# first_pass: store-completion waits on the sync queue, and the vector engine's ordering of per-turn record and attribute staging

A Trainium2 kernel in raw Bass, reviewed for correctness before it was run.

## The reference

~~~python
import numpy as np
import jax
import jax.numpy as jnp
def _softmax(x, axis=-1):
    return jax.nn.softmax(x, axis=axis)
def _gelu(x):
    return jax.nn.gelu(x, approximate=True)
def _silu(x):
    return jax.nn.silu(x)
def _sigmoid(x):
    return jax.nn.sigmoid(x)
def _layernorm(x, axis=-1, eps=1e-05):
    m = jnp.mean(x, axis=axis, keepdims=True)
    v = jnp.var(x, axis=axis, keepdims=True)
    return (x - m) / jnp.sqrt(v + eps)
def _scatter_add(tgt, idx, src, axis=0):
    return tgt.at[idx].add(src)
def _segment_sum(src, seg, n):
    return jax.ops.segment_sum(src, seg, n)
kernel_name = 'mk_gnn_resnorm_d4_gnn_r32_336f22'
def setup_inputs(seed: int=0):
    np.random.seed(seed)
    _w = jnp.asarray
    def _rec_inputs():
        import jax
        import jax.numpy as jnp
        _gk = jax.random.key(seed)
        x = -0.0009044 + 1 * jax.random.normal(jax.random.fold_in(_gk, 1), (3125, 16), jnp.float32)
        _s = jax.random.randint(jax.random.fold_in(_gk, 2), (50000,), 0, 3125, jnp.int32)
        _d = jax.random.randint(jax.random.fold_in(_gk, 3), (50000,), 0, 3125, jnp.int32)
        _loop = jnp.arange(3125, dtype=jnp.int32)
        src = jnp.concatenate([_s, _d, _loop])
        dst = jnp.concatenate([_d, _s, _loop])
        _o = jnp.argsort(dst, stable=True)
        src = src[_o]
        dst = dst[_o]
        edge_attr_4 = 0.000714719 + 1.00021 * jax.random.normal(jax.random.fold_in(_gk, 11), (103125, 4), jnp.float32)
        edge_weight1 = jax.random.uniform(jax.random.fold_in(_gk, 13), (103125, 1), jnp.float32, 0.0, 1)
        node_vec1 = jax.random.uniform(jax.random.fold_in(_gk, 14), (3125, 1), jnp.float32, 0.0, 1)
        return (x, src, dst, edge_attr_4, edge_weight1, node_vec1)
    x, src, dst, edge_attr_4, edge_weight1, node_vec1 = _rec_inputs()
    def _L0_gnn_setup():
        import jax, jax.numpy as jnp
        import numpy as np
        N_NODES = 3125
        N_EDGES = 100000
        D_FEAT = 16
        key = jax.random.key(seed)
        kx, ke = jax.random.split(key)
        x = jax.random.normal(kx, (N_NODES, D_FEAT), dtype=jnp.float32)
        edge_index = jax.random.randint(ke, (2, N_EDGES), 0, N_NODES, dtype=jnp.int64)
        return {'x': x, 'edge_index': edge_index}
    _L0_gnn_all = _L0_gnn_setup()
    _L0_gnn_in = {k: v for k, v in _L0_gnn_all.items() if k in ()}
    del _L0_gnn_all
    def _L1_gnn_setup():
        import jax, jax.numpy as jnp
        import numpy as np
        STALK_DIM = 16
        N_NODES = 50000
        N_EDGES = 12500
        HIDDEN = 64
        key = jax.random.key(seed)
        k1, k2, k3, k4 = jax.random.split(key, 4)
        d = STALK_DIM
        x = jax.random.normal(k1, (N_NODES, d), dtype=jnp.float32)
        edge_index = jax.random.randint(k2, (2, N_EDGES), 0, N_NODES, dtype=jnp.int64)
        W1 = jax.random.normal(k3, (HIDDEN, 2 * d), dtype=jnp.float32) * (1.0 / np.sqrt(2 * d))
        b1 = jnp.zeros((HIDDEN,), dtype=jnp.float32)
        W2 = jax.random.normal(k4, (d, HIDDEN), dtype=jnp.float32) * (1.0 / np.sqrt(HIDDEN))
        b2 = jnp.zeros((d,), dtype=jnp.float32)
        return {'x': x, 'edge_index': edge_index, 'W1': W1, 'b1': b1, 'W2': W2, 'b2': b2}
    _L1_gnn_all = _L1_gnn_setup()
    _L1_gnn_in = {k: v for k, v in _L1_gnn_all.items() if k in ('W1', 'b1', 'W2', 'b2')}
    del _L1_gnn_all
    def _L2_gnn_setup():
        import jax, jax.numpy as jnp
        import numpy as np
        N_NODES = 3125
        N_EDGES = 100000
        FEAT = 16
        def gcn_conv(x, src, dst, W, b):
            n = x.shape[0]
            loop = jnp.arange(n, dtype=src.dtype)
            s = jnp.concatenate([src, loop])
            d = jnp.concatenate([dst, loop])
            deg = jax.ops.segment_sum(jnp.ones_like(d, dtype=x.dtype), d, num_segments=n)
            dinv = jnp.where(deg > 0, jax.lax.rsqrt(deg), 0.0)
            norm = dinv[s] * dinv[d]
            h = x @ W
            msg = h[s] * norm[:, None]
            out = jax.ops.segment_sum(msg, d, num_segments=n)
            return out + b
        key = jax.random.key(seed)
        k1, k2, k3, k4 = jax.random.split(key, 4)
        scale = 1.0 / np.sqrt(FEAT)
        return {'x': jax.random.normal(k1, (N_NODES, FEAT), dtype=jnp.float32), 'edge_index': jax.random.randint(k2, (2, N_EDGES), 0, N_NODES, dtype=jnp.int64) if jax.config.jax_enable_x64 else jax.random.randint(k2, (2, N_EDGES), 0, N_NODES, dtype=jnp.int32), 'W1': jax.random.normal(k3, (FEAT, 16), dtype=jnp.float32) * scale, 'b1': jnp.zeros((16,), dtype=jnp.float32), 'W2': jax.random.normal(k4, (16, FEAT), dtype=jnp.float32) * scale, 'b2': jnp.zeros((FEAT,), dtype=jnp.float32)}
    _L2_gnn_all = _L2_gnn_setup()
    _L2_gnn_in = {k: v for k, v in _L2_gnn_all.items() if k in ('W1', 'b1', 'W2', 'b2')}
    del _L2_gnn_all
    def _L3_gnn_setup():
        import jax, jax.numpy as jnp
        import numpy as np
        N, E = (50000, 25000)
        IN_NF, EDGE_NF, HID, OUT_NF, L = (16, 4, 128, 16, 4)
        def _lin(key, fan_in, fan_out):
            kw, kb = jax.random.split(key)
            bound = 1.0 / np.sqrt(fan_in)
            w = jax.random.uniform(kw, (fan_in, fan_out), jnp.float32, -bound, bound)
            b = jax.random.uniform(kb, (fan_out,), jnp.float32, -bound, bound)
            return (w, b)
        key = jax.random.key(seed)
        ks = jax.random.split(key, 16)
        h = jax.random.normal(ks[0], (N, IN_NF), jnp.float32)
        edge_index = jax.random.randint(ks[1], (2, E), 0, N, jnp.int32)
        edge_attr = jax.random.normal(ks[2], (E, EDGE_NF), jnp.float32)
        node_mask = jnp.ones((N, 1), jnp.float32)
        edge_mask = jnp.ones((E, 1), jnp.float32)
        emb_w, emb_b = _lin(ks[3], IN_NF, HID)
        out_w, out_b = _lin(ks[4], HID, OUT_NF)
        e1 = [_lin(jax.random.fold_in(ks[5], i), 2 * HID + EDGE_NF, HID) for i in range(L)]
        e2 = [_lin(jax.random.fold_in(ks[6], i), HID, HID) for i in range(L)]
        n1 = [_lin(jax.random.fold_in(ks[7], i), 2 * HID, HID) for i in range(L)]
        n2 = [_lin(jax.random.fold_in(ks[8], i), HID, HID) for i in range(L)]
        stk = lambda ps, j: jnp.stack([p[j] for p in ps])
        return {'h': h, 'edge_index': edge_index, 'edge_attr': edge_attr, 'node_mask': node_mask, 'edge_mask': edge_mask, 'emb_w': emb_w, 'emb_b': emb_b, 'edge_w1': stk(e1, 0), 'edge_b1': stk(e1, 1), 'edge_w2': stk(e2, 0), 'edge_b2': stk(e2, 1), 'node_w1': stk(n1, 0), 'node_b1': stk(n1, 1), 'node_w2': stk(n2, 0), 'node_b2': stk(n2, 1), 'out_w': out_w, 'out_b': out_b}
    _L3_gnn_all = _L3_gnn_setup()
    _L3_gnn_in = {k: v for k, v in _L3_gnn_all.items() if k in ('emb_w', 'emb_b', 'edge_w1', 'edge_b1', 'edge_w2', 'edge_b2', 'node_w1', 'node_b1', 'node_w2', 'node_b2', 'out_w', 'out_b')}
    del _L3_gnn_all
    return {'x': x, 'src': src, 'dst': dst, 'edge_attr_4': edge_attr_4, 'edge_weight1': edge_weight1, 'node_vec1': node_vec1, 'L1_gnn_W1': _L1_gnn_in['W1'], 'L1_gnn_b1': _L1_gnn_in['b1'], 'L1_gnn_W2': _L1_gnn_in['W2'], 'L1_gnn_b2': _L1_gnn_in['b2'], 'L2_gnn_W1': _L2_gnn_in['W1'], 'L2_gnn_b1': _L2_gnn_in['b1'], 'L2_gnn_W2': _L2_gnn_in['W2'], 'L2_gnn_b2': _L2_gnn_in['b2'], 'L3_gnn_emb_w': _L3_gnn_in['emb_w'], 'L3_gnn_emb_b': _L3_gnn_in['emb_b'], 'L3_gnn_edge_w1': _L3_gnn_in['edge_w1'], 'L3_gnn_edge_b1': _L3_gnn_in['edge_b1'], 'L3_gnn_edge_w2': _L3_gnn_in['edge_w2'], 'L3_gnn_edge_b2': _L3_gnn_in['edge_b2'], 'L3_gnn_node_w1': _L3_gnn_in['node_w1'], 'L3_gnn_node_b1': _L3_gnn_in['node_b1'], 'L3_gnn_node_w2': _L3_gnn_in['node_w2'], 'L3_gnn_node_b2': _L3_gnn_in['node_b2'], 'L3_gnn_out_w': _L3_gnn_in['out_w'], 'L3_gnn_out_b': _L3_gnn_in['out_b']}
def reference(x, src, dst, edge_attr_4, edge_weight1, node_vec1, L1_gnn_W1, L1_gnn_b1, L1_gnn_W2, L1_gnn_b2, L2_gnn_W1, L2_gnn_b1, L2_gnn_W2, L2_gnn_b2, L3_gnn_emb_w, L3_gnn_emb_b, L3_gnn_edge_w1, L3_gnn_edge_b1, L3_gnn_edge_w2, L3_gnn_edge_b2, L3_gnn_node_w1, L3_gnn_node_b1, L3_gnn_node_w2, L3_gnn_node_b2, L3_gnn_out_w, L3_gnn_out_b):
    import jax
    import jax.numpy as jnp
    def _L0_gnn_ref(x, edge_index):
        import jax, jax.numpy as jnp
        import numpy as np
        N_NODES = 3125
        N_EDGES = 100000
        D_FEAT = 16
        row = edge_index[0]
        col = edge_index[1]
        msg = jnp.take(x, col, axis=0)
        tmp = jnp.take(msg, col, axis=0)
        out = jax.ops.segment_sum(tmp, row, num_segments=x.shape[0])
        return out
    def _L1_gnn_ref(x, edge_index, W1, b1, W2, b2):
        import jax, jax.numpy as jnp
        import numpy as np
        STALK_DIM = 16
        N_NODES = 50000
        N_EDGES = 12500
        HIDDEN = 64
        d = x.shape[1]
        n = x.shape[0]
        src, dst = (edge_index[0], edge_index[1])
        xs, xd = (x[src], x[dst])
        def reflection(a, b):
            h = jax.nn.relu(jnp.concatenate([a, b], axis=1) @ W1.T + b1)
            return h @ W2.T + b2
        def householder(v):
            vn = v / jnp.maximum(jnp.linalg.norm(v, axis=1, keepdims=True), 1e-12)
            return jnp.eye(d, dtype=v.dtype)[None] - 2.0 * vn[:, :, None] * vn[:, None, :]
        F_s = householder(reflection(xs, xd))
        F_d = householder(reflection(xd, xs))
        L_sd = -jnp.einsum('eki,ekj->eij', F_s, F_d)
        ones_e = jnp.ones(src.shape[0], dtype=x.dtype)
        deg = jnp.zeros(n, dtype=x.dtype).at[src].add(ones_e).at[dst].add(ones_e)
        deg_inv_sqrt = 1.0 / jnp.sqrt(jnp.maximum(deg, 1e-05))
        coef = deg_inv_sqrt[src] * deg_inv_sqrt[dst]
        msg_s = coef[:, None] * jnp.einsum('eij,ej->ei', L_sd, xd)
        msg_d = coef[:, None] * jnp.einsum('eji,ej->ei', L_sd, xs)
        out = x - jnp.zeros_like(x).at[src].add(msg_s) - jnp.zeros_like(x).at[dst].add(msg_d)
        return jax.nn.relu(out)
    def _L2_gnn_ref(x, edge_index, W1, b1, W2, b2):
        import jax, jax.numpy as jnp
        import numpy as np
        N_NODES = 3125
        N_EDGES = 100000
        FEAT = 16
        def gcn_conv(x, src, dst, W, b):
            n = x.shape[0]
            loop = jnp.arange(n, dtype=src.dtype)
            s = jnp.concatenate([src, loop])
            d = jnp.concatenate([dst, loop])
            deg = jax.ops.segment_sum(jnp.ones_like(d, dtype=x.dtype), d, num_segments=n)
            dinv = jnp.where(deg > 0, jax.lax.rsqrt(deg), 0.0)
            norm = dinv[s] * dinv[d]
            h = x @ W
            msg = h[s] * norm[:, None]
            out = jax.ops.segment_sum(msg, d, num_segments=n)
            return out + b
        src, dst = (edge_index[0], edge_index[1])
        h = gcn_conv(x, src, dst, W1, b1)
        h = jax.nn.relu(h)
        out = gcn_conv(h, src, dst, W2, b2)
        return out
    def _L3_gnn_ref(h, edge_index, edge_attr, node_mask, edge_mask, emb_w, emb_b, edge_w1, edge_b1, edge_w2, edge_b2, node_w1, node_b1, node_w2, node_b2, out_w, out_b):
        import jax, jax.numpy as jnp
        import numpy as np
        N, E = (50000, 25000)
        IN_NF, EDGE_NF, HID, OUT_NF, L = (16, 4, 128, 16, 4)
        def _lin(key, fan_in, fan_out):
            kw, kb = jax.random.split(key)
            bound = 1.0 / np.sqrt(fan_in)
            w = jax.random.uniform(kw, (fan_in, fan_out), jnp.float32, -bound, bound)
            b = jax.random.uniform(kb, (fan_out,), jnp.float32, -bound, bound)
            return (w, b)
        row, col = (edge_index[0], edge_index[1])
        n = h.shape[0]
        h = h @ emb_w + emb_b
        for i in range(L):
            ef = jnp.concatenate([h[row], h[col], edge_attr], axis=1)
            ef = jax.nn.silu(ef @ edge_w1[i] + edge_b1[i])
            ef = jax.nn.silu(ef @ edge_w2[i] + edge_b2[i])
            ef = ef * edge_mask
            agg = jax.ops.segment_sum(ef, row, num_segments=n)
            nf = jnp.concatenate([h, agg], axis=1)
            nf = jax.nn.silu(nf @ node_w1[i] + node_b1[i])
            nf = nf @ node_w2[i] + node_b2[i]
            h = (h + nf) * node_mask
        out = (h @ out_w + out_b) * node_mask
        return out
    edge_index = jnp.stack([src, dst])
    x = _layernorm(x + _L0_gnn_ref(x, edge_index), axis=-1)
    x = _layernorm(x + _L1_gnn_ref(x, edge_index, L1_gnn_W1, L1_gnn_b1, L1_gnn_W2, L1_gnn_b2), axis=-1)
    x = _layernorm(x + _L2_gnn_ref(x, edge_index, L2_gnn_W1, L2_gnn_b1, L2_gnn_W2, L2_gnn_b2), axis=-1)
    x = _layernorm(x + _L3_gnn_ref(x, edge_index, edge_attr_4, node_vec1, edge_weight1, L3_gnn_emb_w, L3_gnn_emb_b, L3_gnn_edge_w1, L3_gnn_edge_b1, L3_gnn_edge_w2, L3_gnn_edge_b2, L3_gnn_node_w1, L3_gnn_node_b1, L3_gnn_node_w2, L3_gnn_node_b2, L3_gnn_out_w, L3_gnn_out_b), axis=-1)
    return x
_drawn_inputs = setup_inputs
def setup_inputs(seed=0):
    import zlib
    import numpy as np
    out = dict(_drawn_inputs(seed))
    spreads = {'L1_gnn_b1': (0.0, 0.701),
     'L1_gnn_b2': (0.0, 0.506),
     'L2_gnn_b1': (0.0, 0.1),
     'L2_gnn_b2': (0.0, 0.1)}
    factors = {'edge_attr_4': 8.0,
     'edge_weight1': 8.0,
     'L3_gnn_edge_b1': 8.0,
     'L3_gnn_edge_b2': 3.019,
     'L3_gnn_node_b1': 8.0,
     'L3_gnn_node_b2': 2.903,
     'L3_gnn_out_b': 6.313}
    for name, (base, spread) in spreads.items():
        noise = np.random.default_rng([zlib.crc32(name.encode()), seed]).standard_normal(out[name].shape)
        drawn = base * np.exp(spread * noise) if base else spread * noise
        out[name] = jnp.asarray(drawn.astype(out[name].dtype))
    for name, factor in factors.items():
        out[name] = (out[name] * factor).astype(out[name].dtype)
    return out
~~~

## The kernel before

This version passed the check below.

Parts that the change does not touch are left out, as marked.

~~~python
import math
from contextlib import ExitStack
import numpy as np
import concourse.bass as bass
from concourse import mybir
F32 = mybir.dt.float32
BF16 = mybir.dt.bfloat16
I32 = mybir.dt.int32
ALU = mybir.AluOpType
ACT = mybir.ActivationFunctionType
AX = mybir.AxisListType.X
P = 128
N = 3125
E = 103125
F = 16
HID = 128
LAYERS = 4
EA = 4
R1 = 64
BN = 125
BLOCKS = N // BN
COLS = -(-E // P)
LASTROW = E - (P - 1) * COLS
SUBS = 2
TILE = SUBS * P
GROUP = 4
NS = GROUP * SUBS
TURNS = -(-((E + BLOCKS * (TILE - 1)) // TILE) // GROUP)
TILES = TURNS * GROUP
NSUB = TILES * SUBS
ROWC = NSUB + 1
PADSRC = 4000
SC_HALF = 13
SC_TURNS = COLS // (2 * SC_HALF)
W_DST, W_REL, W_VALID, W_EW, W_ATTR, W_DLO, W_DHI, PW = 0, 1, 2, 3, 4, 8, 9, 10
AP9 = 9 * EA
T1W = 2 * R1 + F + 1
EPS_LN = 1e-5
# ... lines 39 to 82 left out
def gather_turn(nc, gp, m, i, idx, rows, table, gathered, rows_used, idx_ready, tiles_before=0, turns_before=0):
    gp.wait_ge(rows_used, tiles_before + (i * GROUP + GROUP))
    gp.sem_inc(m.pool_steps, 1)
    nc.gpsimd.tensor_copy(idx[:, :], (m.meta[:, i * NS:(i + 1) * NS, W_DST] if isinstance(i, int) else
                                      m.meta[:, bass.ds(i * NS, NS), W_DST]).bitcast(I32)).then_inc(idx_ready, 1)
    gp.wait_ge(idx_ready, turns_before + (i + 1))
# ... lines 89 to 92 left out
def one_hots(nc, m, rec, src=None, dst_low=None, dst_high=None):
    for s in range(SUBS):
        if src is not None:
            last = nc.vector.tensor_scalar(src[:, s, :], m.iota[:, 0:BN], rec[:, s, W_REL:W_REL + 1],
                                           rec[:, s, W_VALID:W_VALID + 1], ALU.is_equal, ALU.mult)
        if dst_low is not None:
            last = nc.vector.tensor_scalar(dst_low[:, s, :], m.iota[:, 0:BN], rec[:, s, W_DLO:W_DLO + 1], None,
                                           ALU.is_equal)
        if dst_high is not None:
            last = nc.vector.tensor_scalar(dst_high[:, s, :], m.iota[:, 0:BLOCKS], rec[:, s, W_DHI:W_DHI + 1],
                                           rec[:, s, W_VALID:W_VALID + 1], ALU.is_equal, ALU.mult)
# ... lines 104 to 118 left out
def sb(nc, ctx, name, shape, dt=F32):
    return ctx.enter_context(nc.sbuf_tensor(f"{ctx.name}_{name}", shape, dt))
def bank(nc, ctx, name):
    return ctx.enter_context(nc.psum_tensor(f"{ctx.name}_{name}", [P, 512], F32))
def sems(nc, ctx, names):
    own = [ctx.enter_context(nc.semaphore(f"{ctx.name}_{n}")) for n in names.split()]
# ... lines 125 to 131 left out
def pool_dma_sems(nc, ctx, names):
    return tuple(nc.alloc_semaphore(f"{ctx.name}_{n}") for n in names.split())
def sort_edges(nc, m, src, dst, edge_attr, edge_w):
    NBK = BLOCKS + 1
    with Stage("sort_edges") as ctx:
# ... lines 137 to 205 left out
                                    base=3 * EA - 1, pattern=[[3 * EA, 3]],
                                    channel_multiplier=-1).then_inc(const_ready, 1)
            gp.wait_ge(zeroed, 16 * PW)
            with gp.Fori(0, SC_TURNS) as i:
                for h in range(2):
                    gp.wait_ge(copied, i * 2 + (h + 1))
                    gp.sem_inc(m.pool_steps, 1)
                    for j in range(SC_HALF):
                        gp.indirect_dma_start(m.slots, bass.IndirectOffsetOnAxis(ap=row_buf[:, h, j:j + 1], axis=0),
                                              rec_buf[:, h, j, :], None).then_inc(scattered[h], 16)
        @block.tensor
        def _(pe):
            pe.wait_ge(const_ready, 3)
            pe.wait_ge(counted, 1)
            nc.tensor.matmul(ps[:, 0:NBK], tri[:, :], cnt[:, :], start=True, stop=True)
            nc.tensor.matmul(ps[:, 64:64 + NBK], ones[:, :], cnt[:, :], start=True, stop=True).then_inc(summed, 1)
        @block.scalar
        def _(act):
            act.wait_ge(placed, 1)
            for h in range(2):
                c = h * SC_HALF
                nc.scalar.copy(rec_buf[:, h, :, :], rec[:, c:c + SC_HALF, :])
                nc.scalar.copy(row_buf[:, h, :], row[:, c:c + SC_HALF]).then_inc(copied, 1)
            with act.Fori(1, SC_TURNS) as i:
                for h in range(2):
                    act.wait_ge(scattered[h], i * (16 * SC_HALF))
                    c = i * (2 * SC_HALF) + h * SC_HALF
                    nc.scalar.copy(rec_buf[:, h, :, :], rec[:, bass.ds(c, SC_HALF), :])
                    nc.scalar.copy(row_buf[:, h, :], row[:, bass.ds(c, SC_HALF)]).then_inc(copied, 1)
        @block.vector
        def _(dve):
            link = Links(dve, dve_step)
            link(nc.vector.memset(raw[:, 0, :], PADSRC))
            link(nc.vector.memset(raw[:, 1, :], 0))
            link(nc.vector.memset(raw_w[:, :], 0.0))
            link(nc.vector.memset(raw_a[:, :], 0.0))
            nc.vector.memset(zrow[:, :], 0.0).then_inc(filled, 1)
            dve.wait_ge(loaded_src, 32)
            link(nc.vector.tensor_copy(srcf[:, :], raw[:, 0, :]))
            link(nc.vector.memset(place[:, :], 0.0))
            for b in range(NBK):
                link(nc.vector.tensor_scalar(above[:, :], srcf[:, :], float(BN * (b + 1)), None, ALU.is_ge))
                if b < BLOCKS:
                    link(nc.vector.scalar_tensor_tensor(mask[:, :], srcf[:, :], float(BN * b), above[:, :],
                                                        ALU.is_ge, ALU.subtract))
                else:
                    link(nc.vector.tensor_scalar(mask[:, :], srcf[:, :], float(BN * b), None, ALU.is_ge))
                link(nc.vector.tensor_tensor_scan(csum[:, :], mask[:, :], mask[:, :], 0.0, ALU.add, ALU.max))
                nc.vector.tensor_copy(cnt[:, b:b + 1], csum[:, COLS - 1:COLS])
                link(nc.vector.tensor_tensor(above[:, :], csum[:, :], mask[:, :], ALU.mult))
                link(nc.vector.tensor_tensor(place[:, :], place[:, :], above[:, :], ALU.add))
            nc.vector.tensor_scalar(place[:, :], place[:, :], -1.0, None, ALU.add).then_inc(counted, 1)
            dve.wait_ge(summed, 1)
            dve.wait_ge(const_ready, 3)
            tiles, start, base, step = (small[:, k, :] for k in range(4))
            link(nc.vector.tensor_scalar(tot_i[:, :], ps[:, 64:64 + NBK], float(TILE - 1), None, ALU.add))
            link(nc.vector.tensor_scalar(tot_i[:, :], tot_i[:, :], int(math.log2(TILE)), None,
                                         ALU.logical_shift_right))
            link(nc.vector.tensor_copy(tiles, tot_i[:, :]))
            link(nc.vector.memset(base, 0.0))
            link(nc.vector.tensor_tensor_scan(start, tiles, base, 0.0, ALU.add, ALU.add))
            link(nc.vector.tensor_tensor(start, start, tiles, ALU.subtract))
            link(nc.vector.memset(start[:, BLOCKS:NBK], float(TILES)))
            link(nc.vector.scalar_tensor_tensor(base, start, float(TILE), ps[:, 0:NBK], ALU.mult, ALU.add))
            link(nc.vector.tensor_copy(step[:, 0:1], base[:, 0:1]))
            link(nc.vector.tensor_tensor(step[:, 1:NBK], base[:, 1:NBK], base[:, 0:NBK - 1], ALU.subtract))
            link(nc.vector.tensor_scalar(place[:, :], place[:, :], step[:, 0:1], None, ALU.add))
            for b in range(1, NBK):
                link(nc.vector.tensor_scalar(above[:, :], srcf[:, :], float(BN * b), step[:, b:b + 1],
                                             ALU.is_ge, ALU.mult))
                link(nc.vector.tensor_tensor(place[:, :], place[:, :], above[:, :], ALU.add))
            link(nc.vector.tensor_copy(row[:, :], place[:, :]))
            link(nc.vector.tensor_scalar(hi_i[:, :], row[:, :], int(math.log2(P)), None, ALU.logical_shift_right))
            link(nc.vector.tensor_scalar(lo_i[:, :], row[:, :], P - 1, None, ALU.bitwise_and))
            link(nc.vector.scalar_tensor_tensor(row[:, :], lo_i[:, :], float(ROWC), hi_i[:, :], ALU.mult, ALU.add))
            for a, (w_lo, w_hi, idx, sem) in enumerate(((W_REL, None, 0, None), (W_DLO, W_DHI, 1, loaded_dst))):
                f = srcf if a == 0 else dstf
                if a == 1:
                    dve.wait_ge(loaded_dst, 32)
                    link(nc.vector.tensor_copy(dstf[:, :], raw[:, 1, :]))
                link(nc.vector.tensor_scalar(mask[:, :], f[:, :], float(BN), None, ALU.is_ge))
                for b in range(2, BLOCKS):
                    link(nc.vector.scalar_tensor_tensor(mask[:, :], f[:, :], float(BN * b), mask[:, :],
                                                        ALU.is_ge, ALU.add))
                link(nc.vector.scalar_tensor_tensor(rec[:, :, w_lo], mask[:, :], -float(BN), f[:, :],
                                                    ALU.mult, ALU.add))
                if w_hi is not None:
                    link(nc.vector.tensor_copy(rec[:, :, w_hi], mask[:, :]))
            link(nc.vector.tensor_copy(rec[:, :, W_DST].bitcast(I32), raw[:, 1, :]))
            link(nc.vector.tensor_scalar(rec[:, :, W_VALID], srcf[:, :], float(N), None, ALU.is_lt))
            dve.wait_ge(loaded_w, 32)
            link(nc.vector.tensor_copy(rec[:, :, W_EW], raw_w[:, :]))
            dve.wait_ge(loaded_attr, 32)
            nc.vector.tensor_copy(rec[:, :, W_ATTR:W_ATTR + EA],
                                  raw_a[:, :].rearrange("p (j a) -> p j a", a=EA)).then_inc(placed, 1)
            link(nc.vector.tensor_copy(m.iota[:, :], m.iota_i[:, :]))
            link(nc.vector.tensor_copy(tidx[:, :], m.iota_t[:, :]))
            link(nc.vector.tensor_scalar(tblk[:, :], tidx[:, :], start[0:1, 1:2], None, ALU.is_ge))
            for b in range(2, BLOCKS):
                link(nc.vector.scalar_tensor_tensor(tblk[:, :], tidx[:, :], start[0:1, b:b + 1], tblk[:, :],
                                                    ALU.is_ge, ALU.add))
            link(nc.vector.tensor_copy(m.tile_block[:, :], tblk[:, :]))
            link(nc.vector.memset(m.ones3[:, :], 1.0))
def first_pass(nc, m, x, dst):
    with Stage("first_pass") as ctx:
        yidx = sb(nc, ctx, "y_index", [BN, BLOCKS], I32)
        ynode = sb(nc, ctx, "y_node", [BN, BLOCKS, F + 1])
        idx = [sb(nc, ctx, f"index_buf{b}", [P, NS], I32) for b in range(2)]
        yg = [sb(nc, ctx, f"y_gathered{b}", [P, NS, F + 1]) for b in range(2)]
        rec = sb(nc, ctx, "turn_records", [P, NS, PW])
        parts = sb(nc, ctx, "attr_parts", [P, NS, 3, 3, EA])
        a_hi = sb(nc, ctx, "attr_hi", [P, NS, EA], BF16)
        a_mid = sb(nc, ctx, "attr_mid", [P, NS, EA], BF16)
        a_lo = sb(nc, ctx, "attr_lo", [P, NS, EA], BF16)
        a_rest = sb(nc, ctx, "attr_rest", [P, NS, EA])
        oh = sb(nc, ctx, "one_hot_src", [P, NS, BN])
        dlo = sb(nc, ctx, "one_hot_dst_low", [P, NS, BN], BF16)
        dhi = sb(nc, ctx, "one_hot_dst_high", [P, NS, BLOCKS], BF16)
        ohT_sb = sb(nc, ctx, "one_hot_srcT", [BN, GROUP * TILE], BF16)
        atT_sb = sb(nc, ctx, "attr_partsT", [AP9, GROUP * TILE], BF16)
        zero = sb(nc, ctx, "zeros", [P, BLOCKS * (F + 1)], BF16)
        psT = [bank(nc, ctx, f"one_hot_T_psum{k}") for k in range(2)]
        psA = [bank(nc, ctx, f"attr_T_psum{k}") for k in range(2)]
        psY = bank(nc, ctx, "sum_psum")
        psD = bank(nc, ctx, "degree_psum")
        (yidx_in, y_out, idx_ready, tile_ready, attr_ready, transposed, copied,
         summed, stored0, stored1, half_free, dve_step, ones_set, deg_done, gates) = sems(
            nc, ctx, "yidx_in y_out idx_ready tile_ready attr_ready transposed "
            "copiedT summed stored0 stored1 half_free pass_step ones_set deg_done gates")
        y_in, = pool_dma_sems(nc, ctx, "y_in")
        gathered = (pool_dma_sems(nc, ctx, "gathered00 gathered01 gathered02 gathered03"),
                    pool_dma_sems(nc, ctx, "gathered10 gathered11 gathered12 gathered13"))
        stored = (stored0, stored1)
        block = ctx.enter_context(nc.Block())
        @block.sync
        def _(sp):
            sp.dma_start(yidx[:, :], dst[0:N].rearrange("(p b) -> p b", p=BN)).then_inc(yidx_in, 16)
            sp.dma_start(m.x[:, :, :], x.rearrange("(b p) f -> p b f", p=BN)).then_inc(m.x_in, 16)
            sp.wait_ge(y_in, 16 * BLOCKS)
            sp.wait_ge(ones_set, 1)
            sp.dma_start(m.ytab.rearrange("(p b) f -> p b f", p=BN), ynode[:, :, :]).then_inc(y_out, 16)
            sp.sem_inc(half_free, 2)
            with sp.Fori(0, TURNS) as i:
                for h in range(2):
                    sp.wait_ge(copied, i * GROUP + (2 * h + 2 + 2))
                    cols = slice(h * 2 * TILE, (h + 1) * 2 * TILE)
                    sp.dma_start(m.ohT[bass.ds(i, 1), :, cols].rearrange("o p c -> (o p) c"),
                                 ohT_sb[:, cols]).then_inc(stored[h], 16)
                    sp.dma_start(m.atT[bass.ds(i, 1), :, cols].rearrange("o p c -> (o p) c"),
                                 atT_sb[:, cols]).then_inc(stored[h], 16)
                for h in range(2):
                    sp.wait_ge(stored[h], i * 32 + 32)
                    sp.sem_inc(half_free, 1)
        @block.gpsimd
        def _(gp):
            gp.wait_ge(yidx_in, 16)
            gp.wait_ge(ones_set, 1)
            for b in range(BLOCKS):
                gp.indirect_dma_start(ynode[:, b, 0:F], None, x,
                                      bass.IndirectOffsetOnAxis(ap=yidx[:, b:b + 1], axis=0)).then_inc(y_in, 16)
            gp.wait_ge(y_out, 16)
            def turn(i, b):
                gather_turn(nc, gp, m, i, idx[b], yg[b], m.ytab, gathered[b], summed, idx_ready)
            turn(0, 0)
            with gp.Fori(0, TURNS // 2) as k:
                turn(k * 2 + 1, 1)
                turn(k * 2 + 2, 0)
        @block.vector
        def _(dve):
            link = Links(dve, dve_step)
            nc.vector.memset(ynode[:, :, F:F + 1], 1.0).then_inc(ones_set, 1)
            link(nc.vector.memset(zero[:, :], 0.0))
            PER, first = 5, link.n
            def records(i):
                link.base, link.n = i * PER + first, 0
                dve.wait_ge(transposed, i * GROUP + 1)
                link(nc.vector.tensor_copy(rec[:, :, :], m.meta[:, i * NS:(i + 1) * NS, :] if isinstance(i, int)
                                           else m.meta[:, bass.ds(i * NS, NS), :]))
                split3(nc, link, (a_hi[:, :, :], a_mid[:, :, :], a_lo[:, :, :]), rec[:, :, W_ATTR:W_ATTR + EA],
                       a_rest[:, :, :])
                for k, part in enumerate((a_hi, a_mid, a_lo)):
                    last = nc.vector.tensor_copy(parts[:, :, :, k, :],
                                                 part[:, :, :].unsqueeze(2).to_broadcast([P, NS, 3, EA]))
                last.then_inc(attr_ready, 1)
                assert link.n == PER
            def build(i, u):
                dve.wait_ge(summed, i * GROUP + (u + 1 + GROUP))
                tile = slice(u * SUBS, (u + 1) * SUBS)
                one_hots(nc, m, rec[:, tile, :], oh[:, tile, :], dlo[:, tile, :], dhi[:, tile, :]).then_inc(tile_ready, 1)
            def turn(i):
                records(i)
                for u in range(GROUP):
                    build(i, u)
            turn(0)
            with dve.Fori(1, TURNS) as i:
                turn(i)
            link.base, link.n = first + PER * TURNS, 0
            dve.wait_ge(deg_done, 1)
            link(nc.vector.tensor_copy(m.deg_dst[:, :], psD[0:BN, 0:BLOCKS]))
            link(nc.vector.tensor_copy(m.acc[:, :, :], psY[0:BN, 0:BLOCKS * (F + 1)].rearrange("p (b f) -> p b f", b=BLOCKS)))
        @block.tensor
        def _(pe):
            pe.sem_inc(summed, 2 * GROUP)
            pe.sem_inc(transposed, 1)
            pe.wait_ge(dve_step, 1)
            regs = [pe.alloc_register(f"first_pass_block_of_tile{u}") for u in range(GROUP)]
            by_block = psY[0:BN, 0:BLOCKS * (F + 1)].rearrange("p (b f) -> p b f", b=BLOCKS)
            nc.tensor.matmul(psY[0:BN, 0:BLOCKS * (F + 1)], zero[:, 0:BN], zero[:, :], start=True, stop=False,
                             skip_group_check=True)
            nc.tensor.matmul(psD[0:BN, 0:BLOCKS], zero[:, 0:BN], zero[:, 0:BLOCKS], start=True, stop=False,
                             skip_group_check=True)
            def turn(i, b, n):
                blk = blocks_of(pe, m, i, regs)
                pe.wait_ge(attr_ready, i + 1)
                for u in range(GROUP):
                    pe.wait_ge(tile_ready, i * GROUP + (u + 1))
                    pe.wait_ge(copied, i * GROUP + (u + 1))
                    for s in range(SUBS):
                        nc.tensor.transpose(psT[u % 2][0:BN, s * P:(s + 1) * P], oh[:, u * SUBS + s, :], m.ident[:, :])
                    for s in range(SUBS):
                        last = nc.tensor.transpose(psA[u % 2][0:AP9, s * P:(s + 1) * P],
                                                   parts[:, u * SUBS + s, :, :, :].rearrange("p l k a -> p (l k a)"),
                                                   m.ident[:, :])
                    last.then_inc(transposed, 1)
                    for s in range(SUBS):
                        nc.tensor.matmul(psD[0:BN, 0:BLOCKS], dlo[:, u * SUBS + s, :], dhi[:, u * SUBS + s, :],
                                         start=False, stop=False, skip_group_check=True)
                    pe.wait_ge(gathered[b][u], n * 32 + 32)
                    for s in range(SUBS):
                        last = nc.tensor.matmul(flat(by_block[:, bass.ds(blk[u], 1), :]), oh[:, u * SUBS + s, :],
                                                yg[b][:, u * SUBS + s, :], start=False, stop=False, skip_group_check=True)
                    last.then_inc(summed, 1)
            turn(0, 0, 0)
            with pe.Fori(0, TURNS // 2) as k:
                turn(k * 2 + 1, 1, k)
                turn(k * 2 + 2, 0, k + 1)
            nc.tensor.matmul(psY[0:BN, 0:BLOCKS * (F + 1)], zero[:, 0:BN], zero[:, :], start=False, stop=True,
                             skip_group_check=True)
            nc.tensor.matmul(psD[0:BN, 0:BLOCKS], zero[:, 0:BN], zero[:, 0:BLOCKS], start=False, stop=True,
                             skip_group_check=True).then_inc(deg_done, 1)
        @block.scalar
        def _(act):
            act.sem_inc(copied, 2)
            with act.Fori(0, TURNS) as i:
                for u in range(GROUP):
                    if u % 2 == 0:
                        act.wait_ge(half_free, i * 2 + (u // 2 + 1))
                    act.wait_ge(transposed, i * GROUP + (u + 2))
                    nc.scalar.copy(ohT_sb[:, u * TILE:(u + 1) * TILE], psT[u % 2][0:BN, 0:TILE])
                    nc.scalar.copy(atT_sb[:, u * TILE:(u + 1) * TILE], psA[u % 2][0:AP9, 0:TILE]).then_inc(copied, 1)
def norm_steps(nc, dve, link, m, x, sq, st, var_ready, root_ready):
    for _ in layer_norm(nc, link, x, x, sq, st):
        dve.sem_inc(var_ready, 1)
        dve.wait_ge(root_ready, 1)
def root(nc, act, st, var_ready, root_ready):
    act.wait_ge(var_ready, 1)
    nc.scalar.activation(st, st, ACT.Sqrt).then_inc(root_ready, 1)
def transpose_nodes(nc, pe, m, xo, width, banks, xT, transposed, copied):
    for k in range(-(-BLOCKS // 4)):
        if k >= 2:
            pe.wait_ge(copied, k - 1)
        for b in range(4 * k, min(4 * k + 4, BLOCKS)):
            last = nc.tensor.transpose(banks[k % 2][0:width, (b - 4 * k) * BN:(b - 4 * k + 1) * BN], xo[:, b, :],
                                       m.ident[0:BN, 0:BN])
        last.then_inc(transposed, 1)
def copy_transposed(nc, act, width, banks, xT, transposed, copied):
    for k in range(-(-BLOCKS // 4)):
        act.wait_ge(transposed, k + 1)
        n = min(4 * k + 4, BLOCKS) - 4 * k
        nc.scalar.copy(xT[0:width, 4 * k * BN:(4 * k + n) * BN], banks[k % 2][0:width, 0:n * BN]).then_inc(copied, 1)
def nodes_before_l1(nc, m, w):
    with Stage("nodes_before_l1") as ctx:
        sq = sb(nc, ctx, "squares", [BN, BLOCKS, F])
        st = sb(nc, ctx, "row_stats", [BN, 3, BLOCKS])
        deg = sb(nc, ctx, "degree", [BN, BLOCKS])
        xo = sb(nc, ctx, "x_and_one", [BN, BLOCKS, F + 1])
        xT = sb(nc, ctx, "xT", [F + 1, N])
        w1_sb = sb(nc, ctx, "w1_both", [F + 1, 4, R1])
        to_src = sb(nc, ctx, "rows_of_src", [BN, BLOCKS, T1W])
        to_dst = sb(nc, ctx, "rows_of_dst", [BN, BLOCKS, T1W])
        pT = [bank(nc, ctx, f"xT_psum{k}") for k in range(2)]
        pW = [bank(nc, ctx, f"project_psum{k}") for k in range(2)]
        (var_ready, root_ready, step, w_zero, w_in, bd_zero, bd_in, b2_in, x_ready, transposed, copied, projected, drained,
         deg_ready, deg_root, tab_ready, tab_out) = sems(
            nc, ctx, "var_ready root_ready norm_step w_zero w_in bd_zero bd_in b2_in x_ready xT_psum_ready xT_ready "
            "projected drained deg_ready deg_root table_ready table_out")
        block = ctx.enter_context(nc.Block())
        @block.sync
        def _(sp):
            sp.wait_ge(w_zero, 1)
            w1, b1, w2, b2 = w["L1_gnn_W1"], w["L1_gnn_b1"], w["L1_gnn_W2"], w["L1_gnn_b2"]
            with nc.allow_non_contiguous_dma(reason="a small weight, transposed"):
                for k, part in enumerate((0, 1, 1, 0)):
                    sp.dma_start(w1_sb[0:F, k, :], w1[:, part * F:(part + 1) * F].rearrange("h f -> f h")).then_inc(w_in, 16)
                for k in (0, 3):
                    sp.dma_start(w1_sb[F:F + 1, k, :], b1.rearrange("(o h) -> o h", o=1)).then_inc(w_in, 16)
                for k in range(2):
                    sp.dma_start(m.w2_pair[k * R1:(k + 1) * R1, k * F:(k + 1) * F],
                                 w2.rearrange("f h -> h f")).then_inc(bd_in, 16)
            for r in range(3):
                for k in range(2):
                    sp.dma_start(m.b2_rows[r:r + 1, k * F:(k + 1) * F],
                                 b2.rearrange("(o f) -> o f", o=1)).then_inc(b2_in, 16)
            sp.wait_ge(tab_ready, 1)
            sp.dma_start(m.tab1.rearrange("(b p) f -> p b f", p=BN), to_dst[:, :, :]).then_inc(tab_out, 16)
            sp.wait_ge(tab_out, 16)
        @block.gpsimd
        def _(gp):
            nc.gpsimd.memset(w1_sb[:, :, :], 0.0)
            nc.gpsimd.memset(m.w2_pair[:, :], 0.0).then_inc(w_zero, 1)
        @block.vector
        def _(dve):
            link = Links(dve, step)
            dve.wait_ge(m.x_in, 16)
            link(nc.vector.tensor_tensor(m.x[:, :, :], m.x[:, :, :], m.acc[:, :, 0:F], ALU.add))
            norm_steps(nc, dve, link, m, m.x[:, :, :], sq[:, :, :], st, var_ready, root_ready)
            link(nc.vector.memset(xo[:, :, :], 1.0))
            nc.vector.tensor_copy(xo[:, :, 0:F], m.x[:, :, :]).then_inc(x_ready, 1)
            link(nc.vector.tensor_tensor(deg[:, :], m.acc[:, :, F], m.deg_dst[:, :], ALU.add))
            nc.vector.tensor_scalar(deg[:, :], deg[:, :], 1e-5, None, ALU.max).then_inc(deg_ready, 1)
            dve.wait_ge(deg_root, 1)
            dve.wait_ge(x_ready, 1)
            link(nc.vector.reciprocal(deg[:, :], deg[:, :]))
            for t in (to_src, to_dst):
                nc.vector.tensor_copy(t[:, :, 2 * R1:2 * R1 + F], m.x[:, :, :])
                nc.vector.tensor_copy(t[:, :, 2 * R1 + F], deg[:, :])
            for b in range(BLOCKS):
                dve.wait_ge(projected, b + 1)
                nc.vector.tensor_copy(to_src[:, b, 0:2 * R1], pW[b % 2][0:BN, 0:2 * R1])
                ins = nc.vector.tensor_copy(to_dst[:, b, 0:2 * R1], pW[b % 2][0:BN, 2 * R1:4 * R1])
                ins.then_inc(drained, 1)
# ... lines 537 to 561 left out
def sheaf_edges(nc, m):
    PAIR, HALF = [P, NS, 2, F], NS // 2
    with Stage("sheaf_edges") as ctx:
# ... lines 565 to 590 left out
        (idx_ready, chunk0, chunk1, z_done, z_ready, hid_ready, hid_used, half_in, turn_in, x_in,
         math_done, math_step, tile_ready, summed, zeroed, d_done, act_step, low_ready) = sems(
            nc, ctx, "idx_ready chunk_in0 chunk_in1 z_done z_ready hid_ready hid_used "
            "half_in turn_in x_dst_in math_done math_step tile_ready summed zeroed d_done act_step low_ready")
        gathered = pool_dma_sems(nc, ctx, "gathered0 gathered1 gathered2 gathered3")
        chunk_in = (chunk0, chunk1)
# ... lines 597 to 606 left out
        def _(pe):
# ... lines 608 to 644 left out
            def sums(i, u, blk):
                pe.wait_ge(tile_ready, i * GROUP + (u + 1))
                pe.wait_ge(low_ready, i * GROUP + (u + 1))
                for s in range(u * SUBS, (u + 1) * SUBS):
# ... lines 649 to 654 left out
            def turn(i, summing):
                if summing is not None:
                    sum_blk = blocks_of(pe, m, summing, sum_regs)
                    sums(summing, 0, sum_blk[0])
# ... lines 659 to 661 left out
                for u in range(GROUP):
                    if u == 2:
                        pe.wait_ge(turn_in, i + 1)
                    hidden(i, u, blk[u])
                    if summing is not None and u == 0:
                        sums(summing, 2, sum_blk[2])
                    if u:
                        reflectors(i, u - 1)
                if summing is not None:
                    sums(summing, 3, sum_blk[3])
                reflectors(i, GROUP - 1)
# ... lines 673 to 686 left out
        def _(act):
# ... lines 688 to 691 left out
            def lows(i):
                nc.scalar.copy(low[:, :], m.meta[:, i * NS:(i + 1) * NS, W_DLO] if isinstance(i, int)
                               else m.meta[:, bass.ds(i * NS, NS), W_DLO]).then_inc(act_step, 1)
                act.wait_ge(act_step, i * (1 + GROUP) + 1)
# ... lines 696 to 703 left out
            def turn(i, before):
                if before is not None:
                    lows(before)
                for u in range(GROUP):
# ... lines 708 to 714 left out
                    nc.scalar.copy(x_dst[:, tile, :], rows[:, tile, 2 * R1:T1W]).then_inc(x_in, 1)
                    if before is not None:
                        one_hot_low(before, u)
                act.wait_ge(math_done, i + 1)
# ... lines 719 to 734 left out
        def _(dve):
# ... lines 736 to 743 left out
            def reflect(i):
# ... lines 745 to 764 left out
                dve.sem_inc(math_done, 1)
                link(V.tensor_copy(rec[:, :, :], m.meta[:, i * NS:(i + 1) * NS, :] if isinstance(i, int)
                                   else m.meta[:, bass.ds(i * NS, NS), :]))
                link(tt(dhi[:, :, :], m.iota[:, 0:BLOCKS].unsqueeze(1).to_broadcast([P, NS, BLOCKS]),
                        rec[:, :, W_DHI].unsqueeze(2).to_broadcast([P, NS, BLOCKS]), ALU.is_equal))
            def build(i, u):
# ... lines 771 to 774 left out
                for s in range(u * SUBS, (u + 1) * SUBS):
                    last = tt(wide[:, s, :, :], dhi[:, s, :].unsqueeze(2).to_broadcast([P, BLOCKS, F]),
                              msg[:, s, 1, :].unsqueeze(1).to_broadcast([P, BLOCKS, F]), ALU.mult)
                last.then_inc(tile_ready, 1)
            def turn(i):
                link.base, link.n = i * PER + first, 0
# ... lines 781 to 791 left out
def load_chunks(nc, sp, m, ohT, chunk_in, used, atT=None):
    with sp.Fori(0, TURNS) as i:
        for h in range(2):
            sp.wait_ge(used, i * GROUP + (2 * h + 2))
            cols = slice(h * 2 * TILE, (h + 1) * 2 * TILE)
            sp.dma_start(ohT[:, cols], m.ohT[bass.ds(i, 1), :, cols].rearrange("o p c -> (o p) c")).then_inc(chunk_in[h], 16)
            if atT is not None:
                sp.dma_start(atT[:, cols],
                             m.atT[bass.ds(i, 1), :, cols].rearrange("o p c -> (o p) c")).then_inc(chunk_in[h], 16)
# ... lines 801 to 856 left out
def conv_edges(nc, m, name, b_dram, out, last_conv):
    with Stage(name) as ctx:
# ... lines 859 to 929 left out
        def _(dve):
# ... lines 931 to 954 left out
            link(nc.vector.tensor_tensor(out[:, :, :], out[:, :, :], bias[:, :].unsqueeze(1).to_broadcast(full), ALU.add))
            if not last_conv:
                link(nc.vector.tensor_scalar(out[:, :, :], out[:, :, :], 0.0, None, ALU.max))
CHUNK = 500
CHUNKS = [(c, min(CHUNK, N - c)) for c in range(0, N, CHUNK)]
def embed(nc, m, w):
    with Stage("embed") as ctx:
# ... lines 962 to 965 left out
        pH = [bank(nc, ctx, f"h_psum{k}") for k in range(2)]
        w_in, transposed, copied, projected, stored = sems(nc, ctx, "w_in xT_psum_ready xT_ready projected stored")
        block = ctx.enter_context(nc.Block())
        @block.sync
# ... lines 970 to 974 left out
        def _(pe):
# ... lines 976 to 978 left out
            for k, (c, n) in enumerate(CHUNKS):
                if k >= 2:
                    pe.wait_ge(stored, k - 1)
                nc.tensor.matmul(pH[k % 2][:, 0:n], wt[:, :], xT[:, c:c + n], start=True, stop=True).then_inc(projected, 1)
        @block.scalar
# ... lines 984 to 986 left out
        def _(dve):
            for k, (c, n) in enumerate(CHUNKS):
                dve.wait_ge(projected, k + 1)
                nc.vector.tensor_scalar(m.h[:, c:c + n], pH[k % 2][:, 0:n], bt[:, 0:1], None, ALU.add).then_inc(stored, 1)
def egnn_layers(nc, m, w):
    W_DMAS = 6 + 9 + 3
    with Stage("egnn") as ctx:
# ... lines 994 to 1026 left out
        NC = len(CHUNKS)
        USES = ((TURNS + 1) // 2, TURNS // 2)
# ... lines 1029 to 1035 left out
        def pipeline(eng, steps):
            def turn(i, b, n):
                for u in range(GROUP):
                    for lag, f in enumerate(steps):
                        if lag == 0:
                            f(i, u, b, n)
                        elif u >= lag:
                            f(i, u - lag)
                        elif not isinstance(i, int):
                            f(i - 1, u - lag + GROUP)
            in_turn(eng, turn)
# ... lines 1047 to 1190 left out
        def _(dve):
# ... lines 1192 to 1195 left out
            LAYER_STEPS = 14 + 4 * BLOCKS + NC + TURNS
            with dve.Fori(0, LAYERS) as l:
# ... lines 1198 to 1209 left out
                def build(i, u, b, n):
                    t = l * TILES + i * GROUP
                    if u == 0:
                        ins = nc.vector.tensor_copy(rec[:, :, :], m.meta[:, i * NS:(i + 1) * NS, :] if isinstance(i, int)
                                                    else m.meta[:, bass.ds(i * NS, NS), :])
                        ins.then_inc(step, 1)
# ... lines 1216 to 1282 left out
def program(nc, t, out):
    m = Mem()
    m.nc = nc
    with Stage("kept") as ctx:
# ... lines 1287 to 1297 left out
        m.x_in = ctx.enter_context(nc.semaphore("x_in"))
# ... lines 1299 to 1309 left out
        m.tab3 = nc.dram_tensor("egnn_table_of_dst", (N, HID), F32).ap()
        m.tab1 = nc.dram_tensor("sheaf_table_of_dst", (N, T1W), F32).ap()
        m.pool_steps = ctx.enter_context(nc.semaphore("pool_steps"))
        m.slots = nc.dram_tensor("slot_table", (P * ROWC, PW), F32).ap()
        m.ytab = nc.dram_tensor("y_table", (N, F + 1), F32).ap()
        m.ohT = nc.dram_tensor("one_hot_src_T", (TURNS, BN, GROUP * TILE), BF16).ap()
        m.atT = nc.dram_tensor("attr_parts_T", (TURNS, AP9, GROUP * TILE), BF16).ap()
# ... lines 1317 to 1329 left out
def kernel(**inputs):
# ... lines 1331 to 1334 left out
    for name, a in inputs.items():
        a = np.ascontiguousarray(a)
        arrays["in_" + name] = a
        t[name] = nc.dram_tensor("in_" + name, a.shape, mybir.dt.from_np(a.dtype), kind="ExternalInput").ap()
    out = nc.dram_tensor("out_x", (N, F), F32, kind="ExternalOutput").ap()
# ... lines 1340 to 1342 left out
~~~

## The change

The vector engine should begin copying the next turn's records and splitting the edge attributes while the tensor engine is still transposing the previous turn. The wait on `transposed` therefore moves down to the write of `parts`, the only staging buffer that the tensor engine reads. The reuse of `rec` and the three bf16 parts is guarded by waits on the vector engine's own `tile_ready` and `attr_ready`. On the sync queue, the completion wait and release of the first half are written next to the issue of the second half's stores.

~~~diff
--- before.py
+++ after.py
@@ -352,11 +352,13 @@
                     sp.dma_start(m.ohT[bass.ds(i, 1), :, cols].rearrange("o p c -> (o p) c"),
                                  ohT_sb[:, cols]).then_inc(stored[h], 16)
                     sp.dma_start(m.atT[bass.ds(i, 1), :, cols].rearrange("o p c -> (o p) c"),
                                  atT_sb[:, cols]).then_inc(stored[h], 16)
-                for h in range(2):
-                    sp.wait_ge(stored[h], i * 32 + 32)
-                    sp.sem_inc(half_free, 1)
+                    if h == 1:
+                        sp.wait_ge(stored[0], i * 32 + 32)
+                        sp.sem_inc(half_free, 1)
+                sp.wait_ge(stored[1], i * 32 + 32)
+                sp.sem_inc(half_free, 1)
         @block.gpsimd
         def _(gp):
             gp.wait_ge(yidx_in, 16)
             gp.wait_ge(ones_set, 1)
@@ -377,13 +379,16 @@
             link(nc.vector.memset(zero[:, :], 0.0))
             PER, first = 5, link.n
             def records(i):
                 link.base, link.n = i * PER + first, 0
-                dve.wait_ge(transposed, i * GROUP + 1)
+                if not isinstance(i, int):
+                    dve.wait_ge(tile_ready, i * GROUP)
+                    dve.wait_ge(attr_ready, i * 1)
                 link(nc.vector.tensor_copy(rec[:, :, :], m.meta[:, i * NS:(i + 1) * NS, :] if isinstance(i, int)
                                            else m.meta[:, bass.ds(i * NS, NS), :]))
                 split3(nc, link, (a_hi[:, :, :], a_mid[:, :, :], a_lo[:, :, :]), rec[:, :, W_ATTR:W_ATTR + EA],
                        a_rest[:, :, :])
+                dve.wait_ge(transposed, i * GROUP + 1)
                 for k, part in enumerate((a_hi, a_mid, a_lo)):
                     last = nc.vector.tensor_copy(parts[:, :, :, k, :],
                                                  part[:, :, :].unsqueeze(2).to_broadcast([P, NS, 3, EA]))
                 last.then_inc(attr_ready, 1)
~~~

## The check

The check is the build for the chip, then a run in the instruction-level simulator with its race detector on. The run must end, and the outputs must be finite and agree with the reference within bounds. The ways it can end:

A. it passes
B. a data race: two accesses to the same memory (SBUF, PSUM or DRAM) that nothing orders, a PSUM bank conflict among them
C. a semaphore race: a wait that different increments can meet, or an increment or clear that is not ordered with a wait and can change what the wait sees
D. deadlock or hang: instructions wait on each other for ever, whether the build finds the cycle, the simulator stops, or the run times out
E. NaN or inf turns up in an output or on the way
F. wrong values: finite, but they differ from the reference by more than the check allows
G. a read of memory that was never written or still holds another tile's data, or an access out of bounds
H. the build refuses the kernel: no space, an operand or instruction that the hardware rules do not allow, or a check of the builder such as low-precision accumulation
I. the chip stops the program with an error

## The review, before the run

**Sync queue.** The old trip issued half 0's stores, then half 1's, then waited for `stored[0]`, incremented, waited for `stored[1]` and incremented. In the new text `if h == 1:` comes after both `dma_start` calls of half 1, and the last wait follows the loop. The emitted instruction order is the same. `half_free` starts at 2 and gains 2 per trip. The scalar engine waits for `i * 2 + (u // 2 + 1)`, so trip 1 needs 3 and then 4, which are the releases of halves 0 and 1 of trip 0. `stored[h]` gains 32 per trip against `i * 32 + 32`. Nothing changes here.

**`parts`.** The vector engine writes it and tensor-engine transposes read it. `transposed` starts at 1 and gains one per tile, so `transposed >= i * GROUP + 1` means every transpose of turns 0 to i-1 has completed. The wait now sits directly before the three copies into `parts`, and nothing earlier in `records` writes that buffer. Turn 0 needs 1, supplied by the unconditional `pe.sem_inc(transposed, 1)`.

**`rec`, the place that deserves the least trust.** It is overwritten before the `transposed` wait, so it has lost its old guard. Its readers are `one_hots` and `split3`, both on the vector engine; the tensor engine reads `oh`, `dlo`, `dhi`, `parts` and `yg`, but not `rec`. Program order alone would not be enough: the Trainium skill's VectorE page says that back-to-back vector instructions need a semaphore for a same-engine dependence. The new wait is `tile_ready >= i * GROUP`. Each `build` increments once, on its last instruction, with four builds per turn, so turns 0 to i-1 give exactly 4i. At i = 1 the value 4 is the last build of turn 0; at i = 106 it is 424. No later increment exists yet, so no other increment can meet the wait early.

Only the last `one_hots` instruction increments. The tensor engine already relies on that same increment to cover the earlier writes of `oh` and `dlo`, so in-order completion is an assumption the passing version made too. The reads of `rec` in `split3` precede its linked waits.

**`a_hi`, `a_mid`, `a_lo`.** Turn i-1's copies into `parts` read them, and `split3` rewrites them in turn i. `attr_ready >= i * 1` is met by the increment on the third copy of turn i-1, one per turn. `a_rest` is touched only by linked instructions. The fill of `a_lo` still precedes its copy, because `link` waits after each step; the `transposed` wait between them only adds order.

**Turn 0.** `isinstance(i, int)` skips the new waits, correctly: `rec` and the parts have no earlier use in this stage. The records copy no longer waits for the tensor engine's initial increment, but that increment carried no news of `m.meta`, which `first_pass` does not load.

**Deadlock.** Both new waits concern increments from instructions already issued on the same queue. The `transposed` wait needs turn i-1 only, and that turn's `attr_ready` and tiles have been issued by then. The tensor engine's `attr_ready >= i + 1` is unchanged. No cycle appears.

**Counts and build.** The vector engine issues the same linked instructions, so `assert link.n == PER` and the base `i * PER + first` still hold. Register-valued waits such as `i * GROUP` are used elsewhere, and `i * 1` is the same kind of expression. There are no new tiles, banks or semaphores.

**PSUM and the one-hot buffers.** `psT` and `psA` are still guarded by `copied`. `oh`, `dlo` and `dhi` are still guarded by `summed >= i * GROUP + (u + 1 + GROUP)` with its initial 8.

**Numerics.** The data and arithmetic are unchanged.

The residual risk is how the detector treats a wait on the engine's own semaphore, but `Links` depends on the same thing.

A 93%, B 3%, C 1%, D 1%, E 0%, F 0.5%, G 0.5%, H 1%, I 0%.

Forecast: A.

## The result

The version passed the check.

## An earlier try

An earlier version of this change failed with a data race:

~~~text
RaceCondition: Single-core race (core 0)
WRITE(first_pass_turn_records) without proper synchronization with prior op READ(first_pass_turn_records) which is DVE instruction #324, but this WRITE is only synchronized with DVE instructions through #320.
Prior Instruction I-1173 : DVE TensorScalarPtr wait:S[first_pass_summed]>=5 out=[dt.float32@first_pass_one_hot_src_set:[[1000, 128], [1, 125]]] in=[dt.float32@kept_iota_set:[[128, 128], [1, 125]], dt.float32@first_pass_turn_records_set+1:[[80, 128], [1, 1]], dt.float32@first_pass_turn_records_set+2:[[80, 128], [1, 1]]] op0=AluOpType.is_equal reverse0=False op1=AluOpType.mult reverse1=False apply_transpose=False is_tensor_scalar_addr=False is_scalar_tensor_tensor=False is_tensor_tensor_scan=False negate_second_output=False 
Current Instruction I-1205 : DVE TensorCopy out=[dt.float32@first_pass_turn_records_set:[[80, 128], [1, 80]]] in=[dt.float32@kept_slot_records_set:R[DVE_tmp_1212][[8560, 128], [1, 80]]]  update:S[first_pass_pass_step]++1
~~~

From that version to this one:

~~~diff
--- before.py
+++ after.py
@@ -374,18 +374,21 @@
                 turn(k * 2 + 2, 0)
         @block.vector
         def _(dve):
             link = Links(dve, dve_step)
             nc.vector.memset(ynode[:, :, F:F + 1], 1.0).then_inc(ones_set, 1)
             link(nc.vector.memset(zero[:, :], 0.0))
             PER, first = 5, link.n
             def records(i):
                 link.base, link.n = i * PER + first, 0
+                if not isinstance(i, int):
+                    dve.wait_ge(tile_ready, i * GROUP)
+                    dve.wait_ge(attr_ready, i * 1)
                 link(nc.vector.tensor_copy(rec[:, :, :], m.meta[:, i * NS:(i + 1) * NS, :] if isinstance(i, int)
                                            else m.meta[:, bass.ds(i * NS, NS), :]))
                 split3(nc, link, (a_hi[:, :, :], a_mid[:, :, :], a_lo[:, :, :]), rec[:, :, W_ATTR:W_ATTR + EA],
                        a_rest[:, :, :])
                 dve.wait_ge(transposed, i * GROUP + 1)
                 for k, part in enumerate((a_hi, a_mid, a_lo)):
                     last = nc.vector.tensor_copy(parts[:, :, :, k, :],
                                                  part[:, :, :].unsqueeze(2).to_broadcast([P, NS, 3, EA]))
                 last.then_inc(attr_ready, 1)
~~~

## Which parts matter

Each of these was run through the same check:

- the change without its part at lines 356 to 358 (from `for h in range(2):`) of the kernel before: passed the check
- the change without its part at lines 381 to 381 (from `dve.wait_ge(transposed, i * GROUP + 1)`) of the kernel before: passed the check
- the change without its part at lines 386 to 386 (from `for k, part in enumerate((a_hi, a_mid, a_lo)):`) of the kernel before: failed with a data race ("RaceCondition: Single-core race (core 0) / WRITE(first_pass_attr_parts) without proper synchronization with prior op READ(first_pass_attr_parts) which is PE instruction #7, but this WRITE is only synchronized with PE instructions through #2. / Prior Instruction I-1305 :  PE Matmult out=[dt.float32@first_pass_attr_T_psum0_set:[[512, 36], [1, 128]]] in=[dt.float32@kept_ident_set:[[128, 128], [1, 128]], dt.float32@first_pass_attr_parts_set:[[288, 128], [1, 36]]] start_tensor_calc=True stop_tensor_calc=True is_transpose=True tile_size=(128, 64) tile_position")

## Why

**`rec`, the riskiest place.** Turn i's first linked copy overwrites `rec` while turn i-1's `one_hots` may still be reading it. Both run on the vector engine. The earlier try decides whether queue order is enough for the detector: it had the later `transposed` wait but not the two new ones, and the detector stopped it.

The prior instruction there carries `wait:S[first_pass_summed]>=5`. That is `i * GROUP + (u + 1 + GROUP)` with i = 0 and u = 0, so it is the first one-hot read of turn 0. The write was covered only `through #320`. This fits five linked steps ending at #320, three copies into `parts` at #321 to #323, and the read at #324. The body of `Links` is not printed, so that count is an inference.

The old wait `dve.wait_ge(transposed, i * GROUP + 1)` had covered `rec` by a detour. The tensor engine transposes a tile only after `tile_ready`, so a count of 4i + 1 implied that all the builds of earlier turns had finished. Moving the wait below the `rec` copy lost that cover.

The new line `dve.wait_ge(tile_ready, i * GROUP)` puts it back without the tensor engine. Four builds per turn each increment once, so the count before turn i is exactly 4i: 4 at i = 1 and 424 at i = 106, the last of 107 turns. One count more would wait for `build(i, 0)`, which stands later on the same queue, and would hang. A count for turn i-2 would leave the one-hot reads of turn i-1 uncovered. Neither slip was run.

**`parts`.** The tensor engine's transposes read it and the vector engine rewrites it. The order comes from the moved wait, directly before the three copies. The run without that wait failed with a race on `first_pass_attr_parts`. Its prior read starts at offset 0 of both `parts` and `psA[0]`, so it is the read for the first subtile of tile 0.

Nothing else stood in for the wait. The `summed` waits of turn 0 ask for 5 to 8, and `pe.sem_inc(summed, 2 * GROUP)` grants 8 in advance, so they carry no news of any transpose. The new wait on `tile_ready` does not help here, since it counts builds and not reads by the tensor engine.

**Line 381.** Leaving out this part keeps the old wait at the top and drops the two new ones. That passed. It shows that the old position covers `rec` and the parts as well, and that the new waits are not needed while the old one stands there.

**`a_hi`, `a_mid`, `a_lo`.** Turn i's `split3` rewrites what turn i-1's copies read. The wait `attr_ready >= i * 1` names the last of those copies. The `tile_ready` wait names a later instruction of the same queue, and the detector states its cover as `through` a number, so `attr_ready` is probably redundant. A version with only one of the two waits was not run.

**Sync queue.** The emitted order is the same as before: both halves' stores, then the wait for and release of half 0, then those of half 1. The run without this part passed too, so it has no bearing on the result.

**Not settled.** No run shows whether the change gains time. No printed run has only one of the two new waits; by the inferred count, `attr_ready` alone would name #323 and would not reach the read at #324.

## On a chip

The Trainium skill's VectorE page reports measured stale reads between consecutive vector instructions with no semaphore, but it gives no measurement of a write overtaking an earlier read, which is the earlier try's hazard on `rec`. Whether that try would have given wrong values on a chip is therefore open. The passing version also relies on the increment of a build's last instruction covering that build's earlier ones; this is how the code is written, and nothing shown tests it on a chip.

## The review in hindsight

The forecast was right. The deciding step was to treat `rec` as having "lost its old guard" and to say that "Program order alone would not be enough", then to count the replacement: four increments per turn against `i * GROUP`, 4 at i = 1 and 424 at i = 106. The earlier try confirms this, since without the two waits it raced on exactly that buffer, with a one-hot build as the reader.

The review also separated `parts` from `rec` by asking which engine reads each. The run without the moved wait shows that `parts` does need the tensor engine's count. It found the sync-queue rewrite to be the same instruction order, which agrees with the run that left it out.

It did not say that the wait on `attr_ready` is probably covered by the one on `tile_ready`. It also cited the VectorE page for any same-engine dependence, where that page speaks of a read after a write. Neither point has an effect on the forecast.

## What to carry to other kernels

When a wait is moved later, list every buffer read or written between its old and its new place, and find what the wait gave each of them, including cover that came indirectly through another engine. A wait on a second engine may be the only thing that orders an engine against its own earlier reads; for vector-engine instructions the detector does not accept queue order in its place. Where every earlier access to the buffer is on that engine, look for an increment of its own on the last of them or on a later compute instruction, and count that the awaited value is reached by instructions already issued ahead of the wait; a buffer that another engine reads still needs news of those reads, such as that engine's count, directly or through another engine. Before relying on some other semaphore, subtract its initial grants: a wait that the count given in advance already meets says nothing about the work that the semaphore counts.
